# A change to a kernel

A Trainium2 kernel in raw Bass. Each change is traced through the code before it is run; then its result is given, and at the end why.

## The inputs

From the reference program:

~~~python
kernel_name = 'mk_xattn_ffn_d2_seqx_r4_cd0e2e'
~~~

The reference program's inputs, by name, type and shape:

~~~text
x: float32 [16, 256, 256]
itok_S_0_31: int32 [256]
ctx_1024: float32 [16, 256, 256]
mask_1x1xSxS2_fk1: float32 [1, 1, 256, 256]
L0_ffn_w_red: float32 [256, 16]
L0_ffn_wg: float32 [8, 16]
L0_ffn_W1: float32 [8, 256, 512]
L0_ffn_b1: float32 [8, 512]
L0_ffn_W2: float32 [8, 512, 256]
L0_ffn_b2: float32 [8, 256]
L1_xattn_Wq: float32 [256, 256]
L1_xattn_bq: float32 [256]
L1_xattn_Wk: float32 [256, 256]
L1_xattn_bk: float32 [256]
L1_xattn_Wv: float32 [256, 256]
L1_xattn_bv: float32 [256]
L1_xattn_Wo: float32 [256, 256]
L1_xattn_bo: float32 [256]
L1_ffn_gate_w: float32 [1024, 256]
L1_ffn_up_w: float32 [1024, 256]
L1_ffn_down_w: float32 [256, 1024]
L1_ffn_s_in: float32 [1]
L1_ffn_s_in_down: float32 [1]
~~~

## The kernel

This version passes the check below. Parts that the changes do not touch are left out, as marked.

~~~python
from contextlib import ExitStack
import numpy as np
import concourse.bass as bass
from concourse import mybir
ALU = mybir.AluOpType
ACT = mybir.ActivationFunctionType
AX = mybir.AxisListType
F32 = mybir.dt.float32
BF16 = mybir.dt.bfloat16
F16 = mybir.dt.float16
I32 = mybir.dt.int32
I16 = mybir.dt.int16
U32 = mybir.dt.uint32
P = 128
EPS = 1e-5
FAR = 1.0e6
FP4_MAX, FP8_MAX, BLOCK = 6.0, 448.0, 16
FP8_TINY = 2.0 ** -9
FP8_NORM = 2.0 ** -6
FINE = 2.0 ** -14
GRID = 1.5 * 2.0 ** 32
# ... lines 22 to 24 left out
class Steps:
    def __init__(self, eng, sem):
        self.eng, self.sem, self.n, self.i, self.per, self.start = eng, sem, 0, None, 0, 0
    def enter(self, i, per):
        self.i, self.per, self.start = i, per, self.n
    def leave(self, times):
        assert self.n - self.start == self.per, (self.n - self.start, self.per)
        self.n = self.start + self.per * times
        self.i = None
    def put(self, ins):
        ins.then_inc(self.sem, 1)
        self.n += 1
        return self.n
    def need(self, n=None):
        n = self.n if n is None else n
        self.eng.wait_ge(self.sem, n if self.i is None else self.i * self.per + n)
    def link(self, ins):
        self.put(ins)
        self.need()
def two_layers_kernel(nc, x, itok, ctxT, ctxO, mask, w_redT, wgT, W1, b1, W2, b2,
                      WqT, bq, WkT, bk, WvT, bv, bvc, WoT, bo, gate_w, up_w, down_w, s_in, s_in_down, out):
    NT, D = x.shape
    NB, S = ctxT.shape[1], ctxT.shape[3]
    DC = D // P
# ... lines 49 to 62 left out
    C_LG, C_MR, C_ID = D, D + E2, D + E2 + 2
    R2 = NT + P
    NSL = -(-((NT + E2 * (P - 1)) // P) // 8) * 8
# ... lines 66 to 72 stand in the diff
    FF = gate_w.shape[1] * P
    FT = FF // P
    KW = 64
# ... lines 76 to 81 left out
    with es:
        def sb(name, shape, dt=F32, stack=es):
            return stack.enter_context(nc.sbuf_tensor(name, shape, dt))
# ... lines 85 to 88 left out
        bank = [es.enter_context(nc.psum_tensor(f"bank{i}", [P, 512], F32)) for i in range(2)]
# ... lines 90 to 93 left out
        identb = sb("identb", [P, P], BF16)
        ones = sb("ones", [P, P])
        before = sb("before", [P, P])
# ... lines 97 to 205 left out
        ec = ExitStack()
        X2 = sb("X2", [P, NXT, D], F32, ec)
        st2 = sb("st2", [P, NXT, 6], F32, ec)
        mv2 = sb("mv2", [P, NXT, 2], F32, ec)
        sd2 = sb("sd2", [P, NXT], F32, ec)
        rs2 = sb("rs2", [P, NXT], F32, ec)
        nm2 = sb("nm2", [P, NXT], F32, ec)
        gmx = sb("gmx", [P, 12], F32, ec)
        wraw = sb("wraw", [P, 3, FT * D], F32, ec)
        gT = sb("gT", [P, DC, FF], BF16, ec)
# ... lines 216 to 221 stand in the diff
        ctxo = sb("ctxo", [P, D], F32, ec2)
        ctxoT = sb("ctxoT", [P, DC, P], F32, ec2)
        fo = sb("fo", [P, D], F32, ec2)
# ... lines 225 to 228 left out
        V = sb("V", [P, 2, NH * VW], F32, eg)
# ... lines 230 to 240 left out
        nS = [sb(f"nS{h}", [P, NH, KW], F32, en) for h in range(2)]
        nM = [sb(f"nM{h}", [P, NH], F32, en) for h in range(2)]
# ... lines 243 to 245 left out
        ec2.close()
        NQ = 2 * FF
        hh = [sb(f"hh{h}", [P, NQ], F32, ec) for h in range(2)]
# ... lines 249 to 256 stand in the diff
        xqT = sb("xqT", [P, 4, DC, P], BF16, ec)
        hqT = sb("hqT", [P, 2, FT, P], BF16, ec)
        yo = sb("yo", [P, 2, 2, D], F32, ec)
        ec.close()
# ... lines 261 to 263 left out
        NBX, NBH = 4 * D // BLOCK, 2 * NQ // BLOCK
# ... lines 265 to 271 left out
        def top(a):
            return a.bitcast(BF16).rearrange("p (n t) -> p n t", t=2)[:, :, 1]
# ... lines 274 to 302 left out
        n_kc, n_va, n_bo, n_subv = s_cke, s_cve, s_wo, s_sub
        n_S, n_add, n_max, n_sub, n_exp, n_pT, n_pTe, n_pv = [sem(n) for n in ("n_S", "n_add", "n_max", "n_sub", "n_exp", "n_pT", "n_pTe", "n_pv")]
        n_cn, n_cT, n_cTe, n_wo, n_fin = [sem(n) for n in ("n_cn", "n_cT", "n_cTe", "n_wo", "n_fin")]
        s_wl, s_wmx, s_war, s_wq, s_wT, s_wTe = [sem(n) for n in ("s_wl", "s_wmx", "s_war", "s_wq", "s_wT", "s_wTe")]
# ... lines 307 to 309 left out
        s_h, s_gs, s_nm2, s_x4 = sem("s_h"), sem("s_gs"), sem("s_nm2"), sem("s_x4")
# ... lines 311 to 317 left out
        def _(sp):
            def load_expert(e):
                sp.dma_start(W1s[:, bass.ds(e, 1)], W1[:, bass.ds(e, 1)]).then_inc(s_w, 16)
                sp.dma_start(W2s[:, bass.ds(e, 1)], W2[:, bass.ds(e, 1)]).then_inc(s_w, 16)
# ... lines 322 to 332 left out
            sp.dma_start(b1s[:], b1.rearrange("e h -> (e h)").partition_broadcast(P).rearrange("p (e h) -> p e h", e=E2)).then_inc(s_w, 16)
            sp.dma_start(b2s[:], b2.rearrange("e h -> (e h)").partition_broadcast(P).rearrange("p (e h) -> p e h", e=E2)).then_inc(s_w, 16)
# ... lines 335 to 349 left out
            for e in range(0, E2, 2):
                r = sp.value_load(zi[0:1, e:e + 1], min_val=0, max_val=E2 * R2)
                sp.dma_start(rows_d[bass.ds(r, P), :], zeros[:]).then_inc(s_zd, 16)
# ... lines 353 to 357 left out
            def load_group(g, h):
                for u in range(4):
                    r = sp.value_load(b_row[0:1, bass.ds(g * 4 + u, 1)], min_val=0, max_val=E2 * R2)
                    sp.dma_start(row[h][:, u, :], rows_d[bass.ds(r, P), :]).then_inc(s_ld[h], 16)
# ... lines 362 to 375 left out
            sp.dma_start(gmx[:, 6:7], s_in.partition_broadcast(P)).then_inc(s_wl, 16)
            sp.dma_start(gmx[:, 7:8], s_in_down.partition_broadcast(P)).then_inc(s_wl, 16)
            for n, w in enumerate((gate_w, up_w, down_w)):
                sp.dma_start(wraw[:, n, :], w.rearrange("p t d -> p (t d)")).then_inc(s_wl, 16)
# ... lines 380 to 387 left out
        def _(pool):
# ... lines 389 to 421 left out
            def gather(g):
                pool.sem_inc(s_idle, 1)
                for u in range(count1(g)):
                    pool.indirect_dma_start(xg[g % NXG][:, u, :], None, x,
                                            bass.IndirectOffsetOnAxis(ap=idxu[:, 4 * g + u:4 * g + u + 1], axis=0)).then_inc(s_gath[g % NXG], 16)
            def scatter(g):
                pool.wait_ge(s_pos, g + 1)
                pool.sem_inc(s_idle, 1)
# ... lines 430 to 443 left out
            with pool.Fori(0, NG2 // 2) as i:
                for h in range(2):
                    for u in range(4):
                        pool.wait_ge(s_x2, i * 8 + (h * 4 + u + 1))
                        pool.sem_inc(s_idle, 1)
# ... lines 449 to 453 left out
                pool.wait_ge(s_sc2[h], 64 * (NG2 // 2))
            pool.memset(mv2[:], 0.0)
            pool.memset(X2[:, 0:1, :], 0.0)
# ... lines 457 to 462 stand in the diff
                    st.link(pool.memset(nVB[h][0:KW, :, VW - 1], 1.0))
                    st.link(pool.memset(nVB[h][KW:2 * KW, :, 2 * VW - 1], 1.0))
                    pool.sem_inc(s_kbz, 1)
                def context(b):
                    pool.tensor_copy(nCB[:], ctxs[:, bass.ds(b, 2), :, S - KW:S].rearrange("p b c s -> p c b s")).then_inc(n_cb, 1)
                def subtract(b, q):
                    pool.wait_ge(n_max, b * 2 + (q + 1))
                    pool.sem_inc(s_idle, 1)
                    for m in range(POOLED):
                        ins = pool.tensor_scalar(nS[q][:, m, :], nS[q][:, m, :], nM[q][:, m:m + 1], None, ALU.subtract)
                    ins.then_inc(n_sub, 1)
                def batch(b, p=None):
                    subtract(b, 0)
                    if p is not None:
                        pool.wait_ge(n_kv, p)
                        context(b + 3)
                    subtract(b, 1)
                context(0)
# ... lines 481 to 489 stand in the diff
                pool.sem_inc(s_cv, 1)
                with pool.Fori(0, NB) as b:
# ... lines 492 to 499 stand in the diff
            act.wait_ge(s_const, N_CONST)
            act.activation(tscr[:], epsc[:], ACT.Sqrt)
            act.wait_ge(s_pe0, 2)
            act.activation(rnorm[:, 0, :], bank[7][:, 0:E2], ACT.Sqrt).then_inc(s_sq0, 1)
            act.wait_ge(s_gw, 1)
            for c in range(DC):
                ins = act.copy(ctxs[:, 0:NB, c, S:S + E2], gwp[:, c, 0:E2].unsqueeze(1).broadcast_to([P, NB, E2]))
            ins.then_inc(s_gwc, 1)
            for b in range(2):
                act.wait_ge(s_ge1, b + 1)
                act.copy(gexT[:, b, :], bank[4 + b]).then_inc(s_get, 1)
# ... lines 511 to 541 left out
            for e in range(1, E2, 2):
                r = act.value_load(zi[0:1, e:e + 1], min_val=0, max_val=E2 * R2)
                act.dma_start(rows_d[bass.ds(r, P), :], zeros[:]).then_inc(s_zd, 16)
            act.activation(tscr[:], tscr[:], ACT.Gelu)
            def scores_rows(g, h):
                act.wait_ge(s_dl, g + 1)
                act.activation(th[:], dl[:], ACT.Tanh, scale=0.5).then_inc(s_th, 1)
                for p in range(2):
                    act.wait_ge(s_tb, g * 2 + (p + 1))
                    act.copy(xt[h][:, 2 * p:2 * p + 2].rearrange("p u c t -> p (u c t)"), bank[p][:]).then_inc(s_xtb, 1)
            scores_rows(0, 0)
            with act.Fori(0, NG2 // 2) as i:
                for h in range(2):
# ... lines 555 to 558 left out
                    def hidden_out(u):
                        act.wait_ge(s_ht, g * 4 + (u + 1))
                        act.copy(hidT[:, u % 2].rearrange("p c t -> p (c t)"), bank[4 + u % 2][:]).then_inc(s_hte, 1)
# ... lines 562 to 572 left out
            act.wait_ge(s_cst, 1)
            act.activation(sd2[:, 0:5], mv2[:, 0:5, 1], ACT.Sqrt, bias=epsc[:, 0:1]).then_inc(s_csd, 1)
            def other_rows():
# ... lines 576 to 581 stand in the diff
            act.wait_ge(s_flag, 1)
            narrow = act.value_load(flag[0:1, 0:1], min_val=0, max_val=1)
            with act.If(narrow == 1):
                def rows_norm(bt):
                    act.wait_ge(n_ct, bt)
                    for q in range(2):
                        t = bt * 2 + (q + 1)
                        act.activation(xn3[:, q, :], X2[:, bass.ds(t, 1), :].rearrange("p o d -> p (o d)"), ACT.Identity,
                                       bias=nm2[:, bass.ds(t, 1)], scale=rs2[:, bass.ds(t, 1)]).then_inc(n_xn, 1)
                def rows_out(bt):
                    act.wait_ge(n_ct, bt + 1)
                    act.copy(xt3[:].rearrange("p c s -> p (c s)"), bank[6][:]).then_inc(n_xt, 1)
# ... lines 594 to 599 left out
                def values_out(b, q):
                    act.wait_ge(n_cT, b * 2 + (q + 1))
                    act.copy(ctxoT[:].rearrange("p c q -> p (c q)"), bank[0][:, 0:DC * P]).then_inc(n_cTe, 1)
                def exps(b, q):
                    for k in (1, 0):
                        act.wait_ge((n_sub, n_subv)[k], b * 2 + (q + 1))
# ... lines 606 to 608 left out
                def probs_out(b, q):
                    act.wait_ge(n_pT, b * 2 + (q + 1))
                    act.copy(nPT[q][:], turned).then_inc(n_pTe, 1)
# ... lines 612 to 618 left out
                def context_out(b, h, first=False):
                    if not first:
                        act.wait_ge(n_pv, b * 2 - 2)
                    V4 = bank[1][KW * h:KW * h + KW, D:2 * D].rearrange("p (n t w) -> p n t w", t=2, w=HD)
                    for t in range(2):
                        ins = act.copy(nVB[h][KW * t:KW * t + KW, :, VW * t:VW * t + HD], V4[:, :, t, :])
                    ins.then_inc(n_va, 1)
                def batch(b, h, first=False, second=False, p=None, last=False, end=False):
# ... lines 627 to 632 stand in the diff
                            rows_norm(b + 2)
                    if not end:
# ... lines 635 to 644 stand in the diff
                        keys_out(p)
                    if not end:
                        exps(b, 1)
# ... lines 648 to 671 left out
            with act.Else():
                other_rows()
                with act.Fori(0, NB) as b:
                    act.wait_ge(s_ct, b + 1)
                    act.copy(xt3[:].rearrange("p c s -> p (c s)"), bank[0][:]).then_inc(s_cxt, 1)
# ... lines 677 to 680 left out
                    for j in range(2 * NC4):
# ... lines 682 to 684 left out
                        for k in range(2):
                            ins = act.copy(pt[:, 4 * k:4 * k + 4, :].rearrange("p k q -> p (k q)"), bank[5 + k][:])
                        ins.then_inc(s_pTe, 1)
                        if j % NC4 == NC4 - 1:
# ... lines 689 to 694 stand in the diff
            act.activation(tscr[:], tscr[:], ACT.Silu)
            def rows_norm(g):
                for u in range(4):
                    t = g * 4 + (u + 1)
                    ins = act.activation(x4[:, u, :], X2[:, bass.ds(t, 1), :].rearrange("p o d -> p (o d)"), ACT.Identity,
                                         bias=nm2[:, bass.ds(t, 1)], scale=rs2[:, bass.ds(t, 1)])
                ins.then_inc(s_x4, 1)
                act.wait_ge(s_x4, g + 1)
                act.activation(absx, top(x4[:].rearrange("p u d -> p (u d)")), ACT.Abs).then_inc(s_ax, 1)
            def rows_half(g):
                act.wait_ge(s_vx, g + 1)
# ... lines 706 to 717 stand in the diff
            def silu(t, u, first=False):
                for k in range(2):
# ... lines 720 to 722 left out
                    act.activation(sil[:, u % 2, k * 512:(k + 1) * 512], bank[2 + k][:], ACT.Silu,
                                   scale=gmx[:, 8:9]).then_inc(s_sil, 1)
# ... lines 725 to 728 left out
            def hidden_half(g, p):
                act.wait_ge(s_vh, g * 2 + (p + 1))
                act.mul(hf[p][:], top(wraw[:, p, :]), ABOVE).then_inc(s_fh, 1)
            act.wait_ge(s_gs, 1)
# ... lines 733 to 735 left out
            for u in range(4):
                silu(u, u, first=u < 2)
# ... lines 738 to 747 stand in the diff
            def group(i, first=False, last=False):
                t = i * 4 + 4
# ... lines 750 to 780 left out
        def _(pe):
# ... lines 782 to 917 left out
            pe.transpose(bank[6][0:8, 0:P], bound[:], ident[:]).then_inc(s_bndT, 1)
            pe.wait_ge(s_bnd, 2)
# ... lines 920 to 925 stand in the diff
                    if not first:
                        pe.wait_ge(n_qe, bt)
# ... lines 928 to 931 left out
                def keys_values(p, first=False):
                    pe.wait_ge(n_cb, p + 1)
                    if not first:
                        pe.wait_ge(n_va, p * 2)
# ... lines 936 to 965 left out
                def probs_in(b, q, last=False):
                    pe.wait_ge(n_exp, b * 2 + (q + 1))
                    pe.wait_ge(n_add, b * 2 + (q + 1 if last else q + 2))
# ... lines 969 to 973 left out
                def weigh(b, h, q, first=False):
                    pe.wait_ge(n_pTe, b * 2 + (q + 1))
                    if q == 0:
                        pe.wait_ge(n_va, b + 1)
# ... lines 978 to 997 left out
                    ins.then_inc(n_wo, 1)
                def batch(b, h, first=False, p=None, last=False, end=False):
# ... lines 1000 to 1013 stand in the diff
                        project_turn(b - 1, 1)
                    if not last and not end and b is not NB - 2:
# ... lines 1016 to 1023 stand in the diff
                        weigh(b, h, 0, first=first)
                keys_values(0, first=True)
                rows_in(0, first=True)
                queries(0)
                for c in range(DC):
                    ins = pe.matmul(bank[7][:, 0:D], bvcS[:, c:c + 1].broadcast_to([P, P]), WoS[:, c, :], start=c == 0, stop=c == DC - 1)
# ... lines 1030 to 1041 left out
            with pe.Else():
                with pe.Fori(0, NB) as b:
# ... lines 1044 to 1079 left out
                    for j in range(2 * NC4):
# ... lines 1081 to 1099 left out
                        if c == NC4 - 1:
# ... lines 1101 to 1103 left out
                            ins.then_inc(s_cT, 1)
                            pe.wait_ge(s_cTe, b * 2 + (q + 1))
                            for k in range(DC):
# ... lines 1107 to 1124 stand in the diff
                    for c in range(DC):
                        ins = pe.transpose(bank[0][:].bitcast(BF16)[:, (u * DC + c) * P:(u * DC + c + 1) * P],
                                           xq[:, u, c * P:(c + 1) * P], identb[:])
# ... lines 1128 to 1136 left out
            def up(t, u, first=False):
                for k in range(2):
                    if not first:
                        pe.wait_ge(s_h, 2 * t + (k - 1))
                    for c in range(DC):
                        ins = pe.matmul(bank[4 + k][:], xqT[:, u, c, :], uT[:, c, k * 512:(k + 1) * 512],
                                        start=c == 0, stop=c == DC - 1)
                    ins.then_inc(s_um, 1)
            x_in(0)
            pe.wait_ge(s_xqe, 1)
# ... lines 1147 to 1159 stand in the diff
                    ins = pe.transpose(bank[(6, 0, 6, 6)[u]][:].bitcast(BF16)[:, c * P:(c + 1) * P],
                                       hq[u // 2][:, ((u % 2) * FT + c) * P:((u % 2) * FT + c + 1) * P], identb[:])
                ins.then_inc(s_hT, 1)
# ... lines 1163 to 1199 left out
        def _(v):
            st = Steps(v, s_v)
            tt, ts, red = v.tensor_tensor, v.tensor_scalar, v.tensor_reduce
            def bc(ap, n):
                return ap.unsqueeze(2).broadcast_to([ap.shape[0], ap.shape[1], n])
# ... lines 1205 to 1213 left out
            tt(ohs[:], bm(iota_c[:, 0:E1], 2), bc(itf[:], E1), ALU.is_equal).then_inc(s_dv0, 1)
# ... lines 1215 to 1218 left out
            ts(wredT_s[:], wredT_s[:], wmean[:, 1:2], None, ALU.subtract).then_inc(s_cen, 1)
# ... lines 1220 to 1273 left out
            def stats1(g):
# ... lines 1275 to 1278 left out
                v.sem_inc(s_idle, 1)
# ... lines 1280 to 1292 left out
            def row_stats(g):
# ... lines 1294 to 1298 left out
                v.sem_inc(s_idle, 1)
# ... lines 1300 to 1305 left out
            def choice(g):
# ... lines 1307 to 1310 left out
                v.sem_inc(s_idle, 1)
# ... lines 1312 to 1314 left out
                v.sem_inc(s_idle, 1)
# ... lines 1316 to 1320 left out
                tt(ohb[:, 0:m], oh[:, 0:m], bc(valid[:, 4 * g:4 * g + m], E2), ALU.mult).then_inc(s_oh, 1)
# ... lines 1322 to 1382 left out
            def next_rows(g, h, idx):
# ... lines 1384 to 1386 left out
                tt(dl[:], R[:, :, C_LG:C_LG + E2], bc(lmx[:], E2), ALU.subtract).then_inc(s_dl, 1)
                for u in range(4):
                    ts(xn0[:, u, :], R[:, u, 0:D], R[:, u, C_MR:C_MR + 1], R[:, u, C_MR + 1:C_MR + 2],
                       ALU.subtract, ALU.mult).then_inc(s_xb, 1)
            def next_scores(g, h):
# ... lines 1392 to 1402 left out
                v.sem_inc(s_idle, 1)
# ... lines 1404 to 1440 left out
            red(bound[:, 2:3], boundc[:], AX.X, ALU.max).then_inc(s_bnd, 1)
            v.drain().then_inc(s_bdone, 1)
            v.wait_ge(s_bndT, 1)
            red(boundm[:], bank[6][0:8, 0:P], AX.X, ALU.max).then_inc(s_bnd, 1)
# ... lines 1445 to 1457 left out
            def all_rows(done):
                v.sem_inc(s_idle, 1)
                for t in range(1, NTILE + 1):
                    ins = v.bn_aggr(mv2[:, t, :], st2[:, t, :])
                ins.then_inc(done, 1)
            v.wait_ge(s_bdone, 3)
            v.wait_ge(s_kbz, 1)
            def some_stats(k, steps):
                v.wait_ge(s_cx[k], 16)
                v.sem_inc(s_idle, 1)
# ... lines 1468 to 1470 left out
                v.sem_inc(s_idle, 1)
# ... lines 1472 to 1474 left out
            def inverse_rows(part, steps):
                v.wait_ge(s_csd, part + 1)
                r = (slice(0, 5), slice(5, NXT))[part]
                steps.link(v.reciprocal(rs2[:, r], sd2[:, r]))
                v.scalar_tensor_tensor(nm2[:, r], mv2[:, r, 0], -1.0, rs2[:, r], ALU.mult, ALU.mult).then_inc(s_nm2, 1)
            some_stats(0, st)
            def normed(out_, t):
                src = X2[:, bass.ds(t + 1, 1), :].rearrange("p o d -> p (o d)")
                if len(out_.shape) == 3:
                    src = src.rearrange("p (b k) -> p b k", k=BLOCK)
# ... lines 1485 to 1495 stand in the diff
                def keys_in(p, b, h):
                    v.wait_ge(n_kc, p + 1)
                    tt(nKB[h][:].rearrange("p c (t s) -> p c t s", t=2), nK[:, :, h, :].unsqueeze(2).broadcast_to([P, DC, 2, KW]),
                       own2[:].unsqueeze(1).unsqueeze(3).broadcast_to([P, DC, 2, KW]), ALU.mult).then_inc(n_kb, 1)
                def masked(b, q):
# ... lines 1501 to 1512 stand in the diff
                    stn.link(v.reciprocal(rsum[:], O3[:, :, HD]))
                    tt(nC[q][:].rearrange("p (h w) -> p h w", w=HD), O3[:, :, 0:HD], bc(rsum[:], HD),
                       ALU.mult).then_inc(n_cn, 1)
                def add_rows(b, q):
                    v.wait_ge(n_wo, b * 2 + (q + 1))
                    stn.link(tt(fo[:], bank[0][:, D:2 * D], boS[:], ALU.add))
                    xr = X2[:, bass.ds(b * 2 + (q + 1), 1), :].rearrange("p o d -> p (o d)")
                    tt(xr, fo[:], xr, ALU.add).then_inc(n_fin, 1)
                def new_stats(b, q):
                    v.wait_ge(n_fin, b * 2 + (q + 2))
                    return v.bn_stats(st2[:, bass.ds(b * 2 + (q + 1), 1), :].rearrange("p o w -> p (o w)"),
                                      X2[:, bass.ds(b * 2 + (q + 1), 1), :].rearrange("p o d -> p (o d)"))
# ... lines 1525 to 1531 left out
                masked(0, 0)
                shift(0, 0)
                for k in range(3, 6):
                    some_stats(k, stn)
                keys_in(0, 1, 1)
                masked(0, 1)
                shift(0, 1)
# ... lines 1539 to 1570 stand in the diff
                    divide(b, q)
                    add_rows(b, q)
                    ins = new_stats(b, q)
                stn.link(ins)
                all_rows(s_dst)
            with v.Else():
                stg = Steps(v, s_vg)
# ... lines 1578 to 1581 left out
                with v.Fori(0, NB) as b:
# ... lines 1583 to 1585 left out
                    for n in range(DC):
                        v.wait_ge(s_ck, b * DC + (n + 1))
                        v.scalar_tensor_tensor(KB[:, n, :].rearrange("p (h s) -> p h s", h=HG), bm(bank[1 + n][:, 0:S], HG),
                                               bkS[:, n:n + 1], bc(ownh[:], S), ALU.add, ALU.mult).then_inc(s_cke, 1)
# ... lines 1590 to 1593 left out
                    for j in range(2 * NC4):
# ... lines 1595 to 1604 left out
                        tt(sm[:, j % 2], sm[:, j % 2], bc(nm[:, j % 2, :], S), ALU.subtract).then_inc(s_sub, 1)
                        if c == NC4 - 1:
                            v.wait_ge(s_pv, b * 8 + (j + 1))
                            O3 = bank[7][:, 0:NH * VW].rearrange("p (h w) -> p h w", w=VW)
                            stg.link(v.reciprocal(rsum[:], O3[:, :, HD]))
                            tt(ctxo[:].rearrange("p (h w) -> p h w", w=HD), O3[:, :, 0:HD], bc(rsum[:], HD), ALU.mult).then_inc(s_cn, 1)
                            v.wait_ge(s_wo, b * 2 + (q + 1))
                            stg.link(tt(fo[:], bank[1][:, 0:D], boS[:], ALU.add))
# ... lines 1613 to 1619 stand in the diff
                stg.link(ins)
                all_rows(s_dst)
            v.drain().then_inc(s_cdone, 1)
            v.wait_ge(s_cdone, 4)
            v.wait_ge(s_dsd, 1)
# ... lines 1625 to 1700 stand in the diff
                n = BLOCK // 2
                a = a.rearrange("p (t k b) -> p t k b", t=t, k=BLOCK)
# ... lines 1703 to 1731 left out
            def hidden_scaled(p):
                tt(blocks(wraw[:, p, :], 2), blocks(hh[p][:], 2), each_block(inv4[:, pair_c[p]], 2), ALU.mult).then_inc(s_vh, 1)
# ... lines 1734 to 1743 left out
            def hidden_quantised(p):
                tt(blocks(hq[p][:], 2), blocks(hf[p][:], 2), each_block(scb[:, pair_c[p]], 2), ALU.mult).then_inc(s_hq, 1)
            def product(t, u):
                for k in range(2):
                    v.wait_ge(s_sil, 2 * t + (k + 1))
                    v.wait_ge(s_um, 2 * t + (k + 1))
                    o = (u % 2) * FF + k * 512
                    v.scalar_tensor_tensor(hh[u // 2][:, o:o + 512], bank[4 + k][:], gmx[:, 11:12],
                                           sil[:, u % 2, k * 512:(k + 1) * 512], ALU.mult, ALU.mult).then_inc(s_h, 1)
            def results(g, ks=(0, 1)):
                for k in ks:
                    v.wait_ge(s_dn, g * 4 + (2 * k + 2))
                    v.wait_ge(s_out[k], g * 16 + 16)
                    v.scalar_tensor_tensor(yo[:, k], bank[(1, 7)[k]][:].rearrange("p (t d) -> p t d", t=2), gmx[:, 10:11],
                                           X2[:, bass.ds(g * 4 + (2 * k + 1), 2), :], ALU.mult, ALU.add).then_inc(s_y, 2)
            def group(g, later):
# ... lines 1760 to 1780 left out
                product(t + 2, 2)
                hidden_quantised(1)
                product(t + 3, 3)
                if later:
                    results(g - 1, (1,))
            rows_sizes(0)
# ... lines 1787 to 1796 stand in the diff
                group(i + 1, True)
                st.leave(NTILE // 4 - 2)
# ... lines 1799 to 1810 left out
def kernel(x, itok_S_0_31, ctx_1024, mask_1x1xSxS2_fk1, L0_ffn_w_red, L0_ffn_wg, L0_ffn_W1, L0_ffn_b1, L0_ffn_W2,
# ... lines 1812 to 1817 left out
    B, S, D = x.shape
    NH, HD = 16, D // 16
    FF = L1_ffn_gate_w.shape[0]
# ... lines 1821 to 1829 left out
    def part(a, axis):
# ... lines 1831 to 1865 left out
    args = [nc.dram_tensor(f"in_{k}", a.shape, mybir.dt.from_np(a.dtype), kind="ExternalInput").ap()
            for k, a in arrays.items()]
    args.append(nc.dram_tensor("out", (B * S, D), F32, kind="ExternalOutput").ap())
# ... lines 1869 to 1873 left out
~~~

## The check

Each version is built for the chip and then run in the instruction-level simulator with its race detector on. The run must end, and the outputs must be finite and agree with the reference within bounds. A version can fail by a data race, a semaphore race, a deadlock, NaN or inf, wrong values, a read of memory that it has not written, or a refusal by the build. The simulator fills memory that was never written with NaN and refuses most reads of bytes that still belong to an earlier tile.

## Change 1, to the kernel above

~~~diff
--- before.py
+++ after.py
@@ -66,7 +66,8 @@
     NG2 = NSL // 4
     NSX = NSL + 8
     NH = 16
-    POOLED = 9
+    POOLED = 7
+    SLOTS = 8
     HD = D // NH
     VW = HD + 1
     NC4 = NH // 4
@@ -216,6 +217,13 @@
         uT = sb("uT", [P, DC, FF], BF16, ec)
         dT = sb("dT", [P, FT, D], BF16, ec)
         ec2 = ExitStack()
+        NWB = 3 * FT * D // BLOCK
+        wq = sb("wq", [P, 3 * FT * D], BF16, ec2)
+        wblk = sb("wblk", [P, 6, NWB], F32, ec2)
+        wblkb = sb("wblkb", [P, NWB], BF16, ec2)
+        wt = sb("wt", [P, 3 * FT * D // SLOTS], F32, ec2)
+        wb1 = sb("wb1", [P, 3 * FT * D // SLOTS], F16, ec2)
+        wb2 = sb("wb2", [P, 3 * FT * D // SLOTS], F16, ec2)
         xn3 = sb("xn3", [P, 2, D], F32, ec2)
         xt3 = sb("xt3", [P, DC, S], F32, ec2)
         rsum = sb("rsum", [P, NH], F32, ec2)
@@ -249,8 +257,6 @@
         qb1 = sb("qb1", [P, NQ], F16, ec)
         qb2 = sb("qb2", [P, NQ], F16, ec)
         hq = [sb(f"hq{h}", [P, NQ], BF16, ec) for h in range(2)]
-        blk = sb("blk", [P, 6, 3 * NQ // BLOCK], F32, ec)
-        blkb = sb("blkb", [P, 3 * NQ // BLOCK], BF16, ec)
         sil = sb("sil", [P, 2, FF], F32, ec)
         x4 = sb("x4", [P, 4, D], F32, ec)
         xq = sb("xq", [P, 4, D], BF16, ec)
@@ -457,6 +463,9 @@
             pool.memset(X2[:, NTILE + 1:NXT, :], 0.0).then_inc(s_kbz, 1)
             pool.wait_ge(s_flag, 1)
             narrow = pool.value_load(flag[0:1, 0:1], min_val=0, max_val=1)
+            def weight_maxima():
+                pool.wait_ge(s_wmx, 1)
+                pool.partition_all_reduce(gmx[:, 3:6], gmx[:, 0:3], P, bass.bass_isa.ReduceOp.max).then_inc(s_war, 1)
             with pool.If(narrow == 1):
                 for h in range(2):
                     st.link(pool.memset(nVB[h][:], 0.0))
@@ -481,9 +490,11 @@
                 pool.wait_ge(n_kv, 1)
                 context(2)
                 batch(0)
-                with pool.Fori(0, NB // 2 - 2) as i:
-                    batch(i * 2 + 1, p=i + 2)
-                    batch(i * 2 + 2)
+                batch(1, p=2)
+                weight_maxima()
+                with pool.Fori(0, NB // 2 - 3) as i:
+                    batch(i * 2 + 3, p=i + 3)
+                    batch(i * 2 + 4)
                 for b in range(NB - 3, NB):
                     batch(b)
             with pool.Else():
@@ -492,8 +503,7 @@
                     pool.wait_ge(s_cv, b + 1)
                     pool.tensor_copy(cb[:], ctxs[:, bass.ds(b, 1), :, 0:S].rearrange("p o c s -> p (o c) s")).then_inc(s_cb, 1)
                 pool.wait_ge(s_cv, NB + 1)
-            pool.wait_ge(s_wmx, 1)
-            pool.partition_all_reduce(gmx[:, 3:6], gmx[:, 0:3], P, bass.bass_isa.ReduceOp.max).then_inc(s_war, 1)
+                weight_maxima()
             pool.drain().then_inc(s_cdone, 1)
         @block.scalar
         def _(act):
@@ -576,6 +586,10 @@
                 act.wait_ge(s_cst, NTILE // 4)
                 act.activation(sd2[:, 5:NXT], mv2[:, 5:NXT, 1], ACT.Sqrt, bias=epsc[:, 0:1]).then_inc(s_csd, 1)
                 act.activation(tscr[:], tscr[:], ACT.Exp)
+            def weights_out(t):
+                act.wait_ge(s_wT, t + 1)
+                to = (gT[:, :, 0:512], gT[:, :, 512:1024], uT[:, :, 0:512], uT[:, :, 512:1024], dT[:, :, 0:P], dT[:, :, P:2 * P])[t]
+                act.copy(to, bank[(1, 6)[t % 2]][:].bitcast(BF16).rearrange("p (c o) -> p c o", c=DC if t < 4 else FT)).then_inc(s_wTe, 1)
             act.wait_ge(s_cw, 16 * 10)
             act.mul(bq4[:], bqS[:], 0.25).then_inc(s_add, 1)
             act.wait_ge(s_add, 1)
@@ -627,6 +641,10 @@
                     if not first:
                         probs_out(b - 1, 1)
                         values_out(b - 1, 0)
+                    if last:
+                        weights_out(0)
+                    if end:
+                        weights_out(3)
                     if not last and not end:
                         queries_out(b + 1, 1 - h)
                         if b is not NB - 2:
@@ -635,10 +653,17 @@
                         exps(b, 0)
                     if not last and not end:
                         context_out(b + 1, 1 - h, first=first)
+                    if last:
+                        weights_out(1)
                     if not first:
                         values_out(b - 1, 1)
                     if not end:
                         probs_out(b, 0)
+                    if last:
+                        weights_out(2)
+                    if end:
+                        weights_out(4)
+                        weights_out(5)
                     if not last and not end and b is not NB - 2:
                         rows_out(b + 2)
                     if p is not None:
@@ -689,6 +714,8 @@
                             act.wait_ge(s_cT, b * 2 + (j // NC4 + 1))
                             act.copy(ctxoT[:].rearrange("p c q -> p (c q)"), bank[0][:, 0:DC * P]).then_inc(s_cTe, 1)
                 act.wait_ge(s_fin, 2 * NB)
+                for t in range(6):
+                    weights_out(t)
             act.drain().then_inc(s_cdone, 1)
             act.wait_ge(s_dst, 1)
             act.activation(sd2[:], mv2[:, :, 1], ACT.Sqrt, bias=epsc[:, 0:1]).then_inc(s_dsd, 1)
@@ -706,12 +733,6 @@
                 act.mul(xf, top(x4[:].rearrange("p u d -> p (u d)")), ABOVE).then_inc(s_fx, 1)
             act.wait_ge(s_nm2, 3)
             rows_norm(0)
-            for n in range(2):
-                for k in range(2):
-                    act.wait_ge(s_wT, 2 * n + k + 1)
-                    ins = act.copy((gT, uT)[n][:, :, k * 512:(k + 1) * 512],
-                                   bank[k][:].bitcast(BF16).rearrange("p (c o) -> p c o", c=DC))
-                    ins.then_inc(s_wTe, 1)
             def x_out(g):
                 act.wait_ge(s_xqT, g + 1)
                 act.copy(xqT[:].rearrange("p u c t -> p (u c t)"), bank[0][:].bitcast(BF16)).then_inc(s_xqe, 1)
@@ -738,10 +759,6 @@
                 if u:
                     hidden_size(u - 1, u - 1)
             hidden_size(3, 3)
-            for t in range(DC):
-                act.wait_ge(s_wT, 4 + t + 1)
-                act.copy(dT[:, :, t * P:(t + 1) * P], bank[t][:].bitcast(BF16)
-                         .rearrange("p (c o) -> p c o", c=FT)).then_inc(s_wTe, 1)
             def hidden_out(g, u):
                 act.wait_ge(s_hT, g * 4 + (u + 1))
                 act.copy(hqT[:, u % 2].rearrange("p c t -> p (c t)"), bank[(6, 0, 6, 6)[u]][:].bitcast(BF16)).then_inc(s_hTe, 1)
@@ -920,6 +937,18 @@
             pe.transpose(bank[6][0:1, P:P + 8], boundm[:], ident[0:8, 0:8]).then_inc(s_bndT, 1)
             pe.wait_ge(s_flag, 1)
             narrow = pe.value_load(flag[0:1, 0:1], min_val=0, max_val=1)
+            def weights_in(r):
+                if r == 0:
+                    pe.wait_ge(s_wq, SLOTS)
+                if r >= 2:
+                    pe.wait_ge(s_wTe, r - 1)
+                for m in range(8):
+                    if r < 4:
+                        o, d = (m % DC * 4 + m // DC) * P, r * 8 * P + m * P
+                    else:
+                        o, d = m * P, r * 8 * P + m * P
+                    ins = pe.transpose(bank[(1, 6)[r % 2]][:].bitcast(BF16)[:, o:o + P], wq[:, d:d + P], identb[:])
+                ins.then_inc(s_wT, 1)
             with pe.If(narrow == 1):
                 def rows_in(bt, first=False):
                     pe.wait_ge(n_xn, bt * 2 + 2)
@@ -1000,14 +1029,23 @@
                     if not first:
                         probs_in(b - 1, 1, last=end)
                         project_turn(b - 1, 0)
+                    if end:
+                        weights_in(3)
                     if not last and not end:
                         queries(b + 1)
                     if not first:
                         project(b - 1, 0)
+                    if last:
+                        pe.wait_ge(n_va, NB)
+                        weights_in(0)
                     if not end:
                         score(b, h, 1, first=first)
                     if not first:
                         weigh(b - 1, 1 - h, 1)
+                    if last:
+                        weights_in(1)
+                    if end:
+                        weights_in(4)
                     if not end:
                         probs_in(b, 0)
                     if not first:
@@ -1016,8 +1054,12 @@
                         rows_in(b + 2)
                     if p is not None:
                         keys_values(p)
+                    if end:
+                        weights_in(5)
                     if not first:
                         project(b - 1, 1)
+                    if last:
+                        weights_in(2)
                     if not last and not end:
                         score(b + 1, 1 - h, 0)
                     if not end:
@@ -1107,18 +1149,10 @@
                                 ins = pe.matmul(bank[1][:, 0:D], ctxoT[:, k, :], WoS[:, k, :], start=k == 0, stop=k == DC - 1)
                             ins.then_inc(s_wo, 1)
                 pe.wait_ge(s_fin, 2 * NB)
+                for t in range(6):
+                    weights_in(t)
             pe.drain().then_inc(s_cdone, 1)
-            for n in range(2):
-                pe.wait_ge(s_wq, n + 1)
-                for k in range(2):
-                    if n:
-                        pe.wait_ge(s_wTe, k + 1)
-                    for c in range(DC):
-                        for t in range(4):
-                            o, d = (c * 4 + t) * P, ((4 * k + t) * DC + c) * P
-                            ins = pe.transpose(bank[k][:].bitcast(BF16)[:, o:o + P], hq[n % 2][:, d:d + P], identb[:])
-                    ins.then_inc(s_wT, 1)
-            pe.wait_ge(s_wTe, 4)
+            pe.wait_ge(s_wTe, 6)
             def x_in(g):
                 pe.wait_ge(s_xq, g + 1)
                 for u in range(4):
@@ -1147,13 +1181,6 @@
             for u in range(4):
                 gate(u, u, first=u == 0)
                 up(u, u, first=u == 0)
-            pe.wait_ge(s_wq, 3)
-            for t in range(DC):
-                for c in range(FT):
-                    ins = pe.transpose(bank[t][:].bitcast(BF16)[:, c * P:(c + 1) * P],
-                                       hq[0][:, (t * FT + c) * P:(t * FT + c + 1) * P], identb[:])
-                ins.then_inc(s_wT, 1)
-            pe.wait_ge(s_wTe, 6)
             def hidden_in(i, u):
                 pe.wait_ge(s_hq, i * 2 + (u // 2 + 1))
                 for c in range(FT):
@@ -1485,11 +1512,67 @@
                 return ts(out_, src,
                           mv2[:, bass.ds(t + 1, 1), 0:1].rearrange("p o d -> p (o d)"), rs2[:, bass.ds(t + 1, 1)],
                           ALU.subtract, ALU.mult)
-            def weight_sizes():
-                v.wait_ge(s_wl, 16 * 5)
+            spans = [slice(n * NWB // 3, (n + 1) * NWB // 3) for n in range(3)]
+            tiles = (4 * FT, 4 * FT, DC)
+            amax, e8, m8_, sc8, inv8, tmp = (wblk[:, k] for k in range(6))
+            def weight_sizes(steps, ns):
+                for n in ns:
+                    ins = red(amax[:, spans[n]].rearrange("p (t b) -> p t b", t=tiles[n]),
+                              wraw[:, n, :].rearrange("p (t k b) -> p t b k", t=tiles[n], k=BLOCK), AX.X, ALU.max,
+                              apply_absolute_value=True)
+                steps.link(ins)
+            def weight_maxima():
                 for n in range(3):
-                    ins = red(gmx[:, n:n + 1], wraw[:, n, :], AX.X, ALU.max, apply_absolute_value=True)
+                    ins = red(gmx[:, n:n + 1], amax[:, spans[n]], AX.X, ALU.max)
                 ins.then_inc(s_wmx, 1)
+            def weight_scales(steps):
+                v.wait_ge(s_war, 1)
+                steps.link(v.reciprocal(gmx[:, 3:6], gmx[:, 3:6]))
+                steps.link(ts(gmx[:, 3:6], gmx[:, 3:6], FP8_MAX * FP4_MAX, None, ALU.mult))
+                for n in range(3):
+                    ins = ts(tmp[:, spans[n]], amax[:, spans[n]], 1.0 / FP4_MAX, gmx[:, 3 + n:4 + n], ALU.mult, ALU.mult)
+                steps.link(ins)
+                steps.link(ts(amax, tmp, FP8_MAX, None, ALU.min))
+                steps.link(ts(e8.bitcast(I32), amax.bitcast(I32), 0x7F800000, None, ALU.bitwise_and))
+                steps.link(ts(m8_, e8, FP8_NORM, 1.5 * 2.0 ** 20, ALU.max, ALU.mult))
+            def weight_inverses(steps):
+                steps.link(tt(tmp, amax, m8_, ALU.add))
+                steps.link(tt(sc8, tmp, m8_, ALU.subtract))
+                steps.link(ts(tmp, sc8, FP8_TINY, None, ALU.max))
+                steps.link(v.reciprocal(inv8, tmp))
+                ts(wblkb[:], sc8, 1.0 / FINE, None, ALU.mult)
+                for n in range(3):
+                    ins = ts(inv8[:, spans[n]], inv8[:, spans[n]], gmx[:, 3 + n:4 + n], FINE, ALU.mult, ALU.mult)
+                steps.link(ins)
+            def activation_scales(steps):
+                steps.link(ts(gmx[:, 8:10], gmx[:, 3:5], gmx[:, 6:7], None, ALU.mult))
+                steps.link(ts(gmx[:, 10:11], gmx[:, 5:6], gmx[:, 7:8], None, ALU.mult))
+                steps.link(v.reciprocal(gmx[:, 8:11], gmx[:, 8:11]))
+                steps.link(ts(gmx[:, 11:12], gmx[:, 9:10], gmx[:, 7:8], 1.0 / FP4_MAX, ALU.mult, ALU.mult))
+                v.sem_inc(s_gs, 1)
+            NGU, NDN = 2 * FT * D // SLOTS, FT * D // SLOTS
+            TGU, BDN = 8 * FT // SLOTS, D * FT // DC // BLOCK // SLOTS
+            def weight_part(buf):
+                return (buf[:, 0:NGU].rearrange("p (t k b) -> p t k b", t=TGU, k=BLOCK),
+                        buf[:, NGU:NGU + NDN].rearrange("p (t k b) -> p t k b", t=DC, k=BLOCK))
+            def weight_slot(k, a):
+                return (a[:, 0:2 * FT * D][:, bass.ds(k * NGU, NGU)].rearrange("p (t k b) -> p t k b", t=TGU, k=BLOCK),
+                        a[:, 2 * FT * D:3 * FT * D].rearrange("p (t k b) -> p t k b", t=DC, k=BLOCK)[:, :, :, bass.ds(k * BDN, BDN)])
+            def weight_blocks(k, a):
+                gu = a[:, 0:2 * NWB // 3][:, bass.ds(k * (NGU // BLOCK), NGU // BLOCK)].rearrange("p (t b) -> p t b", t=TGU)
+                dn = a[:, spans[2]].rearrange("p (t b) -> p t b", t=DC)[:, :, bass.ds(k * BDN, BDN)]
+                return [x.unsqueeze(2).broadcast_to([P, x.shape[1], BLOCK, x.shape[2]]) for x in (gu, dn)]
+            def weight_scaled(k, steps):
+                for to, src, m in zip(weight_part(wt), weight_slot(k, wraw[:].rearrange("p n d -> p (n d)")), weight_blocks(k, inv8)):
+                    ins = tt(to, src, m, ALU.mult)
+                steps.link(ins)
+                steps.link(ts(wb1[:], top(wt[:]), FP4_MAX * FINE, -FP4_MAX * FINE, ALU.min, ALU.max))
+            def weight_rounded(k, steps):
+                steps.link(ts(wb1[:].bitcast(I16), wb1[:].bitcast(I16), 1, None, ALU.bitwise_or))
+                steps.link(ts(wb2[:].bitcast(I16), wb1[:].bitcast(I16), GRID, GRID, ALU.add, ALU.subtract))
+                for to, src, m in zip(weight_slot(k, wq), weight_part(wb2), weight_blocks(k, wblkb)):
+                    ins = tt(to, src, m, ALU.mult)
+                ins.then_inc(s_wq, 1)
             with v.If(narrow == 1):
                 stn = Steps(v, s_vn)
                 v.wait_ge(s_kbz, 3)
@@ -1501,12 +1584,19 @@
                     v.wait_ge(n_S, b * 2 + (q + 1))
                     tt(nS[q][:].rearrange("p (k m) s -> p k m s", k=4), scored.rearrange("p k (m s) -> p k m s", m=4),
                        maskS[:, q, S - KW:S].unsqueeze(1).unsqueeze(1).broadcast_to([P, 4, 4, KW]), ALU.add).then_inc(n_add, 1)
-                def shift(b, q):
+                def shift(b, q, full=False):
                     v.wait_ge(n_add, b * 2 + (q + 1))
-                    red(nM[q][:], nS[q][:], AX.X, ALU.max).then_inc(n_max, 1)
-                    v.wait_ge(n_max, b * 2 + (q + 1))
+                    if full:
+                        stn.link(red(nM[q][:], nS[q][:], AX.X, ALU.max))
+                        v.sem_inc(n_max, 1)
+                    else:
+                        red(nM[q][:], nS[q][:], AX.X, ALU.max).then_inc(n_max, 1)
+                        v.wait_ge(n_max, b * 2 + (q + 1))
                     rest = nS[q][:, POOLED:NH, :]
                     tt(rest, rest, bc(nM[q][:, POOLED:NH], KW), ALU.subtract).then_inc(n_subv, 1)
+                    if full:
+                        rest = nS[q][:, 0:POOLED, :]
+                        tt(rest, rest, bc(nM[q][:, 0:POOLED], KW), ALU.subtract).then_inc(n_sub, 1)
                 def divide(b, q):
                     v.wait_ge(n_pv, b * 2 + (q + 1))
                     O3 = bank[7][:, 0:NH * VW].rearrange("p (h w) -> p h w", w=VW)
@@ -1539,32 +1629,46 @@
                 for k in range(6, NTILE // 4):
                     some_stats(k, stn)
                 inverse_rows(1, stn)
+                v.wait_ge(s_wl, 16 * 5)
+                weight_sizes(stn, (0, 1))
                 masked(1, 0)
                 v.wait_ge(n_fin, 1)
-                with v.Fori(0, NB // 2 - 1) as i:
-                    stn.enter(i, 8)
-                    for b, h, p in ((i * 2 + 1, 1, i + 1), (i * 2 + 2, 0, i + 1)):
-                        divide(b - 1, 0)
-                        shift(b, 0)
-                        keys_in(p, b + 1, 1 - h)
-                        add_rows(b - 1, 0)
-                        new_stats(b - 1, 0)
-                        masked(b, 1)
-                        divide(b - 1, 1)
-                        shift(b, 1)
-                        add_rows(b - 1, 1)
-                        new_stats(b - 1, 1)
-                        masked(b + 1, 0)
-                    stn.leave(NB // 2 - 1)
+                def batch(b, h, p, full=False, between=None, behind=None):
+                    divide(b - 1, 0)
+                    shift(b, 0, full)
+                    keys_in(p, b + 1, 1 - h)
+                    if between:
+                        between()
+                    add_rows(b - 1, 0)
+                    masked(b, 1)
+                    new_stats(b - 1, 0)
+                    divide(b - 1, 1)
+                    shift(b, 1, full)
+                    if behind:
+                        behind()
+                    add_rows(b - 1, 1)
+                    masked(b + 1, 0)
+                    new_stats(b - 1, 1)
+                batch(1, 1, 1, between=lambda: weight_sizes(stn, (2,)), behind=weight_maxima)
+                batch(2, 0, 1, full=True)
+                batch(3, 1, 2, behind=lambda: weight_scales(stn))
+                batch(4, 0, 2, between=lambda: weight_inverses(stn), behind=lambda: activation_scales(stn))
+                with v.Fori(0, SLOTS // 2) as i:
+                    stn.enter(i, 8 + 2 * 4)
+                    batch(i * 2 + 5, 1, i + 3, between=lambda: weight_scaled(i * 2, stn), behind=lambda: weight_rounded(i * 2, stn))
+                    batch(i * 2 + 6, 0, i + 3, between=lambda: weight_scaled(i * 2 + 1, stn),
+                          behind=lambda: weight_rounded(i * 2 + 1, stn))
+                    stn.leave(SLOTS // 2)
+                batch(NB - 3, 1, NB // 2 - 1)
+                batch(NB - 2, 0, NB // 2 - 1)
                 b = NB - 1
                 divide(b - 1, 0)
                 shift(b, 0)
                 add_rows(b - 1, 0)
+                masked(b, 1)
                 new_stats(b - 1, 0)
-                masked(b, 1)
                 divide(b - 1, 1)
                 shift(b, 1)
-                weight_sizes()
                 add_rows(b - 1, 1)
                 new_stats(b - 1, 1)
                 for q in range(2):
@@ -1613,7 +1717,15 @@
                             xr = X2[:, bass.ds(b * 2 + (q + 1), 1), :].rearrange("p o d -> p (o d)")
                             tt(xr, fo[:], xr, ALU.add).then_inc(s_fin, 1)
                     stg.leave(NB)
-                weight_sizes()
+                v.wait_ge(s_wl, 16 * 5)
+                weight_sizes(stg, range(3))
+                weight_maxima()
+                weight_scales(stg)
+                weight_inverses(stg)
+                activation_scales(stg)
+                for k in range(SLOTS):
+                    weight_scaled(k, stg)
+                    weight_rounded(k, stg)
                 v.wait_ge(s_fin, 2 * NB)
                 for t in range(1, NTILE + 1):
                     ins = v.bn_stats(st2[:, t, :], X2[:, t, :])
@@ -1625,76 +1737,6 @@
             st.link(v.reciprocal(rs2[:], sd2[:]))
             st.link(ts(rs2[:], rs2[:], gmx[:, 6:7], 1.0 / FP4_MAX, ALU.mult, ALU.mult))
             v.scalar_tensor_tensor(nm2[:], mv2[:, :, 0], -1.0, rs2[:], ALU.mult, ALU.mult).then_inc(s_nm2, 1)
-            def scales(parts):
-                n, spans = 0, []
-                for src, nt, nb, gs in parts:
-                    spans.append(slice(n, n + nt * nb))
-                    n += nt * nb
-                amax, e8, m8_, sc8, inv8, tmp = (blk[:, r, 0:n] for r in range(6))
-                for (src, nt, nb, gs), o in zip(parts, spans):
-                    ins = red(amax[:, o].rearrange("p (t b) -> p t b", t=nt), src.rearrange("p t k b -> p t b k"),
-                              AX.X, ALU.max, apply_absolute_value=True)
-                st.link(ins)
-                for (src, nt, nb, gs), o in zip(parts, spans):
-                    ins = ts(tmp[:, o], amax[:, o], 1.0 / FP4_MAX, gs, ALU.mult, ALU.mult)
-                st.link(ins)
-                st.link(ts(amax, tmp, FP8_MAX, None, ALU.min))
-                st.link(ts(e8.bitcast(I32), amax.bitcast(I32), 0x7F800000, None, ALU.bitwise_and))
-                st.link(ts(m8_, e8, FP8_NORM, 1.5 * 2.0 ** 20, ALU.max, ALU.mult))
-                st.link(tt(tmp, amax, m8_, ALU.add))
-                st.link(tt(sc8, tmp, m8_, ALU.subtract))
-                st.link(ts(tmp, sc8, FP8_TINY, None, ALU.max))
-                st.link(v.reciprocal(inv8, tmp))
-                ts(blkb[:, 0:n], sc8, 1.0 / FINE, None, ALU.mult)
-                for (src, nt, nb, gs), o in zip(parts, spans):
-                    ins = ts(inv8[:, o], inv8[:, o], gs, FINE, ALU.mult, ALU.mult)
-                st.link(ins)
-            def values(*parts, fill=None):
-                room = ((qb1[:], qb2[:]), (wraw[:, 2, 0:NQ // 2].bitcast(F16), wraw[:, 2, NQ // 2:NQ].bitcast(F16)))
-                last = [None, None]
-                def each(op):
-                    for k, (dst, src, a, nt, nb, o, read, done) in enumerate(parts):
-                        if last[k]:
-                            st.need(last[k])
-                        n = nt * nb * BLOCK
-                        last[k] = st.put(op(parts[k], room[k][0][:, 0:n], room[k][1][:, 0:n]))
-                def v4(ap, part):
-                    return ap.rearrange("p (t k b) -> p t k b", t=part[3], k=BLOCK)
-                def spread(ap, part):
-                    nt, nb, o = part[3:6]
-                    return (ap[:, o:o + nt * nb].rearrange("p (t b) -> p t b", t=nt).unsqueeze(2)
-                            .broadcast_to([P, nt, BLOCK, nb]))
-                each(lambda q, b1, b2: tt(v4(q[2], q), q[1], spread(blk[:, 4], q), ALU.mult))
-                each(lambda q, b1, b2: ts(b1, top(q[2]), FP4_MAX * FINE, -FP4_MAX * FINE, ALU.min, ALU.max))
-                if fill:
-                    fill(0)
-                each(lambda q, b1, b2: ts(b1.bitcast(I16), b1.bitcast(I16), 1, None, ALU.bitwise_or))
-                for q in parts:
-                    if q[6]:
-                        v.sem_inc(q[6], 1)
-                if fill:
-                    fill(1)
-                each(lambda q, b1, b2: ts(b2.bitcast(I16), b1.bitcast(I16), GRID, GRID, ALU.add, ALU.subtract))
-                if fill:
-                    fill(2)
-                for k, q in enumerate(parts):
-                    st.need(last[k])
-                    tt(v4(q[0], q), v4(room[k][1][:, 0:q[3] * q[4] * BLOCK], q), spread(blkb[:], q), ALU.mult).then_inc(q[7], 1)
-                    if fill and k == 0:
-                        fill(3)
-            v.wait_ge(s_war, 1)
-            st.link(v.reciprocal(gmx[:, 3:6], gmx[:, 3:6]))
-            st.link(ts(gmx[:, 3:6], gmx[:, 3:6], FP8_MAX * FP4_MAX, None, ALU.mult))
-            weights = [(wraw[:, n, :].rearrange("p (t k b) -> p t k b", t=nt, k=BLOCK), nt, FT * D // nt // BLOCK,
-                        gmx[:, 3 + n:4 + n]) for n, nt in enumerate((4 * FT, 4 * FT, DC))]
-            scales(weights)
-            for n in range(2):
-                values((hq[n][:], weights[n][0], hh[0][:], *weights[n][1:3], NQ // BLOCK * n, None, s_wq))
-            st.link(ts(gmx[:, 8:10], gmx[:, 3:5], gmx[:, 6:7], None, ALU.mult))
-            st.link(ts(gmx[:, 10:11], gmx[:, 5:6], gmx[:, 7:8], None, ALU.mult))
-            st.link(v.reciprocal(gmx[:, 8:11], gmx[:, 8:11]))
-            st.link(ts(gmx[:, 11:12], gmx[:, 9:10], gmx[:, 7:8], 1.0 / FP4_MAX, ALU.mult, ALU.mult))
-            v.sem_inc(s_gs, 1)
             for k in range(2):
                 v.sem_inc(s_out[k], 16)
             def halves(a, temps, t, nb, out_):
@@ -1787,10 +1829,8 @@
             block_scales(rows_c)
             rows_scaled()
             rows_quantised(0)
-            v.wait_ge(s_wT, 2)
-            values((hq[0][:], weights[2][0], wraw[:, 0, :], *weights[2][1:3], 2 * NQ // BLOCK, None, s_wq),
-                   fill=lambda u: product(u, u))
-            v.wait_ge(s_wT, 6)
+            for u in range(4):
+                product(u, u)
             group(0, False)
             with v.Fori(0, NTILE // 4 - 2) as i:
                 st.enter(i, 19)
~~~

### Trace

1. Hunks in order.
 - POOLED 9→7; SLOTS = 8.
 - SBUF: wq, wblk, wblkb, wt, wb1, wb2 join ec2; blk and blkb leave ec.
 - Pool: `weight_maxima` (s_wmx, s_war, gmx) moves after batch(1); batch 2 disappears from the Pool list.
 - ACT: `weights_out` (banks 1 and 6, s_wT, s_wTe) goes into the last two batches; the old copies go.
 - PE: `weights_in` (wq, banks 1 and 6, s_wq, s_wT, s_wTe) likewise.
 - DVE: quantisation of the weights becomes slot work inside the batches; `shift` gains `full`; masked and new_stats swap; `scales`, `values` and their waits go.

2. Sizes. gT slices end at 1024, so FF = 1024 and FT = 8. dT has two P-wide slices, so D = 256 and DC = 2. NWB = 3·8·256/16 = 384. The new ec2 tiles take 12288 + 9216 + 768 + 3072 + 1536 + 1536 = 28416 bytes per partition. ec2 closes before hh is taken, so these bytes overlap later tiles. The left-out allocations prevent a total.

3. Do the slot shapes agree? NGU = 512 and TGU = 8 give (8, 16, 4); the gate/up amax slice is 32 blocks over 8 tiles, again 4. NDN = 256 gives (2, 16, 8), and BDN = 256·8/2/16/8 = 8. Slots 0 to 7 cover 4096 gate/up elements and 64 down blocks per tile. `inv8` and `wblkb` are written in `weight_inverses` before slot 0. The shapes hold.

4. Batch counts. The DVE list is 1 to 4, then four trips of two (5..12), then NB-3, NB-2 and the tail. Thirteen follows twelve if NB = 16. Pool runs 0, 1, then NB//2-3 = 5 trips covering 3..12, then 13, 14, 15. Batch 2 is absent on Pool and is `full=True` on DVE. The context index p = i+3 begins at 3 after p=2 in batch 1, as before.

5. `stn.enter(i, 8 + 2 * 4)`: each batch has two links in divide and two in add_rows, which is 4, and two batches give 8. Each slot adds two links in `weight_scaled` and two in `weight_rounded`; two slots add 8. The total of 16 matches the assertion. The slot's s_wq increment is outside Steps.

6. Does PE read wq too early? `weights_in(0)` waits for s_wq 8; the eighth slot ends in DVE batch 12, before batch 13. PE's last batch does not precede that in DVE order, and nothing in DVE batches 5..12 waits for PE's weight transposes. This wait cannot close a cycle with them.

7. Weight banks. In the last batch `pe.wait_ge(n_va, NB)` precedes the first write to bank 1, so context_out has emptied it. r = 0..5 alternate banks 1, 6, and r ≥ 2 waits for s_wTe ≥ r-1, the copy from the same bank two rounds earlier. ACT copies t = 0..5 in that order, each after s_wT ≥ t+1. Bank 6 takes rows_in, skipped in the tail. The exact bank of `scored` and `turned` is in left-out lines. gT, uT and dT are complete on s_wTe 6 before PE reads them.

8. The weight maxima cycle: DVE issues s_wmx in batch 1 behind shift(1,1). Pool waits for it after its batch(1), which needs n_max 4, already raised. DVE waits for s_war only in batch 3, so there is no deadlock. `weight_maxima` on DVE reads amax after `weight_sizes` was linked.

9. DVE dependent reads: `weight_scales` links each step, the three-span ts work is linked by its last instruction, and VectorE completes in FIFO order. wb2 is rewritten by the next slot behind linked steps that follow the earlier reads. `v.sem_inc(s_gs, 1)` follows a link, so the sequencer increment is safe; the PSUM page of the Trainium skill warns that a sequencer increment by itself does not signal completion.

10. `full`, with numbers. Pool raises n_sub to 1, 2, 3, 4 for (0,0), (0,1), (1,0), (1,1). DVE then raises n_sub for (2,0) and (2,1) by `tt(rest, ...).then_inc(n_sub, 1)`, and Pool takes over at (3,0). ACT's exps waits `(n_sub, n_subv)[k], b * 2 + (q + 1)`. So n_sub now has two engines incrementing it in turn, and each handover needs an order.

11. Handover DVE→Pool: Pool's subtract(3,0) waits n_max ≥ 7. DVE raises n_max to 7 in batch 3, in queue order behind shift(2,1). That handover is ordered.

12. Handover Pool→DVE: is Pool's subtract(1,1) complete before DVE raises n_sub for (2,0)? DVE between shift(1,1) and shift(2,0) runs weight_maxima (increment only), add_rows(0,1) with n_wo ≥ 2, masked(2,0) with n_S ≥ 5, new_stats, and divide(1,0) with n_pv ≥ 3. None names n_sub or s_war.

13. Does an indirect chain supply it? n_pv 3 comes from PE weigh(1,0), which waits n_pTe ≥ 3 and n_va ≥ 2. In PE's order score(2,0) and weigh(1,0) stand at the end of batch 1; probs_in(1,1), the first to need n_exp 4, opens batch 2. On ACT, probs_out(1,0) precedes exps(1,1), which is the last entry of its batch 1 and the only waiter for n_sub 4. Pool's context(4) for PE's keys stands before subtract(1,1) in Pool's queue, so it orders nothing behind it. No printed chain carries subtract(1,1) into DVE's shift(2,0).

14. Consequence: with n_sub at 3, DVE's (2,0) increment can bring it to 4 and satisfy ACT's exps(1,1) wait while Pool is still subtracting heads 0..6 in nS[1]. The usual timing favours Pool, since it starts at n_max 4 and DVE has several operations first, but the architecture page of the Trainium skill says engines synchronise only through semaphores. Left-out waits in score or weigh could supply an edge, though none printed does.

15. Remaining places. The else branch runs all six weights in order after s_fin, with SLOTS slots issued by DVE before its s_fin wait; PE's s_wq 8 is met. Removed s_wT waits protected hh[0] and wraw temporaries that the weights no longer use. The s_cdone barrier of four separates ec2's weight tiles from hh.

16. Weighing: shapes, slots, bank reuse and counts hold on the printed lines. The one fault found is n_sub shared by Pool and DVE with an unordered handover at batch 2, where a wait for 4 can be met by either engine's increment. The expected first failure is a semaphore race; a pass would need an ordering in unprinted waits.

Verdict before the run: it fails with a semaphore race (chance of passing: 35 in 100).

### Result

The version failed with a semaphore race.

~~~text
SemaphoreRace: DVE (I-7932) increments semaphore 215:n_sub from 4 to 5 and is not ordered after Activation (I-1621)'s wait for it >= 4, which can be met by Pool (I-998) (incremented it to 4) and also by this update: on hardware the wait may pass after either.
~~~

## Trying a fix

Steps 12 to 14 found this. Pool's `subtract(1, 1)` is the increment to 4; DVE's `shift(2, 0, full)` makes 4 to 5 unordered after it, while ACT's `exps(1, 1)` waits for 4. DVE must wait for the preceding count before its own `n_sub` increment.

~~~diff
--- before.py
+++ after.py
@@ -1596,4 +1596,5 @@
                     tt(rest, rest, bc(nM[q][:, POOLED:NH], KW), ALU.subtract).then_inc(n_subv, 1)
                     if full:
+                        v.wait_ge(n_sub, b * 2 + q)
                         rest = nS[q][:, 0:POOLED, :]
                         tt(rest, rest, bc(nM[q][:, 0:POOLED], KW), ALU.subtract).then_inc(n_sub, 1)
~~~

The wait for 4 puts DVE's increment behind every increment that ACT's wait counted; for (2, 1) the wait for 5 is met by DVE itself. Pool needs only `n_max` 4 and an `n_kv` that earlier PE work likely supplies, so no cycle is expected. The return to Pool is ordered by `n_max` 7. Bank 6 and the space total rest partly on left-out lines and could hide a second fault. Chance of passing: 77 in 100.

The patched version passed the check.

The run confirms that a DVE wait on the preceding count closes the reported race; the patched version was not run on a chip. It cures the fault and keeps DVE's share of batch 2. It gives up the overlap of DVE's `n_sub` subtraction for (2, 0) with Pool's `subtract(1, 1)`. The wait for 5 follows DVE's own increment, and no run tested whether it is needed. The forecast's `n_kv` supplier rests on left-out lines.

## Why change 1 failed

For a wait for at least a count, an increment that it did not count is safe when ordered after the wait, or after the increments that the wait counted. The message states the first half; the second is how semaphore order is judged. In the passing kernel Pool alone raised `n_sub`, in its own queue order.

On a chip the early pass would read unsubtracted scores on that timing (not run); engines synchronise only through semaphores, by the architecture page.

The trace in hindsight. Steps 12 to 14 decided it. The result settles step 14's doubt about left-out waits: none supplies the order.

Step 15 is false in "Removed s_wT waits protected hh[0] and wraw temporaries": `v.wait_ge(s_wT, 2)` and `v.wait_ge(s_wT, 6)` held back writes of `hq[0]`, which PE's transposes read.

Step 13's "last entry" for `exps(1, 1)` rests on left-out lines. The recounted 28416 bytes, 16 links and slot shapes hold.

To carry over. When some batches of a step move to another engine but keep the same semaphore, check at each handover that the new engine's first increment is ordered after the old engine's last one, or after the wait that counts it; otherwise make the new engine wait for the old engine's last count, or count the moved work on the new engine's own semaphore.
